# A change to a kernel

A Trainium2 kernel in raw Bass for eight cores. Each change is traced through the code before it is run; then its result is given, and at the end why.

## The inputs

From the reference program:

~~~python
kernel_name = 'mk_recurrent_d1_jaxref_1024_553e65'
def setup_inputs(seed: int = 0):
    np.random.seed(seed)
    _w = jnp.asarray
    def _L0_attn_setup():
        import jax, jax.numpy as jnp
        import numpy as np
        B, T, D = (4, 2048, 1024)
        H, DK = (8, 64)
        EPS = 1e-06
        def _xavier(key, shape):
            fan_in, fan_out = (shape[1], shape[0])
            lim = float(np.sqrt(6.0 / (fan_in + fan_out)))
            return jax.random.uniform(key, shape, jnp.float32, -lim, lim)
        def _phi(u):
            return jax.nn.elu(u) + 1.0
        key = jax.random.key(seed)
        ks = jax.random.split(key, 7)
        x = jax.random.normal(ks[0], (B, T, D), jnp.float32)
        W_Q = _xavier(ks[1], (H * DK, D))
        W_K = _xavier(ks[2], (H * DK, D))
        W_V = _xavier(ks[3], (H * DK, D))
        W_g_w = _xavier(ks[4], (H * DK, D))
        W_g_b = jax.random.normal(ks[5], (H * DK,), jnp.float32) * 0.02
        W_O = _xavier(ks[6], (D, H * DK))
        decay_log = jnp.zeros((H,), jnp.float32)
        return {'x': x, 'W_Q': W_Q, 'W_K': W_K, 'W_V': W_V, 'W_g_w': W_g_w, 'W_g_b': W_g_b, 'W_O': W_O, 'decay_log': decay_log}
    _L0_attn_in = _L0_attn_setup()
    def _L0_ffn_setup():
        import jax, jax.numpy as jnp
        import numpy as np
        import math
        BETA = 0.9
        THRESHOLD = 1.0
        NUM_STEPS = 5
        ALPHA = 2.0
        @jax.custom_vjp
        def spike_fn(u):
            return (u > 0).astype(u.dtype)
        def _spike_fwd(u):
            return (spike_fn(u), u)
        def _spike_bwd(u, g):
            s = jnp.pi / 2.0 * ALPHA * u
            return (g * (ALPHA / 2.0) / (1.0 + s * s),)
        spike_fn.defvjp(_spike_fwd, _spike_bwd)
        key = jax.random.key(seed)
        k1, k2, k3 = jax.random.split(key, 3)
        n_embd = 1024
        x = jax.random.normal(k1, (4, 2048, n_embd), dtype=jnp.float32)
        W_fc = jax.random.normal(k2, (4 * n_embd, n_embd), dtype=jnp.float32) / math.sqrt(n_embd)
        W_proj = jax.random.normal(k3, (n_embd, 4 * n_embd), dtype=jnp.float32) / math.sqrt(4 * n_embd)
        return {'x': x, 'W_fc': W_fc, 'W_proj': W_proj}
    _L0_ffn_in = _L0_ffn_setup()
    _d = {
        "L0_attn_x": _L0_attn_in["x"],
        "L0_attn_W_Q": _L0_attn_in["W_Q"],
        "L0_attn_W_K": _L0_attn_in["W_K"],
        "L0_attn_W_V": _L0_attn_in["W_V"],
        "L0_attn_W_g_w": _L0_attn_in["W_g_w"],
        "L0_attn_W_g_b": _L0_attn_in["W_g_b"],
        "L0_attn_W_O": _L0_attn_in["W_O"],
        "L0_attn_decay_log": _L0_attn_in["decay_log"],
        "L0_ffn_W_fc": _L0_ffn_in["W_fc"],
        "L0_ffn_W_proj": _L0_ffn_in["W_proj"],
    }
    _x0 = _d["L0_attn_x"]
    _d["L0_attn_x"] = jax.random.normal(jax.random.fold_in(jax.random.key(seed), 1), (8, 4096, 1024), dtype=_x0.dtype)
    del _x0
    return _d
~~~

## The kernel

This version passes the check below. Parts that the changes do not touch are left out, as marked.

~~~python
import numpy as np
import ml_dtypes
import concourse.bass as bass
import concourse.mybir as mybir
from concourse.bass_utils import run_bass_kernel_spmd
F32 = mybir.dt.float32
BF16 = mybir.dt.bfloat16
AF = mybir.ActivationFunctionType
ALU = mybir.AluOpType
P = 128
D = 1024
FH = 512
H = 8
DKH = 64
FF = 4096
CH = 128
SW = 4 * CH
NFT = FF // P
EPS_LN = 1e-5
EPS_AT = 1e-6
THS = [0.24419428096993973, 0.4639691338428854, 0.6861859295255306,
       0.9059607823984763, 1.0839784132255623]
def build_program(T):
    NCH = T // CH
    NS = NCH // 4
    NB = 8 * NS
    NG = 16 * NS
    NX0 = min(9, NCH)
    assert T % SW == 0 and NS >= 2
    nc = bass.Bass("TRN2", target_bir_lowering=False)
    def din(name, shape, dt):
        return nc.dram_tensor(name, shape, dt, kind="ExternalInput").ap()
    x_d = din("x_tok", [NCH, P, D], F32)
    wq_d = din("wq", [P, 8 * FH], F32)
    wk_d = din("wk", [P, 8 * FH], F32)
    wv_d = din("wv", [P, 8 * FH], F32)
    wg_d = din("wg", [P, 8 * FH], F32)
    wo_d = din("wo", [P, 4 * D], F32)
    fc_d = din("fc", [P, 8 * FF], F32)
    pj_d = din("pj", [P, 32 * D], F32)
    cb_d = din("cb", [P, 4 * P], BF16)
    cf_d = din("cf", [P, 5], F32)
    cr_d = din("cr", [1, P + H], F32)
    out_d = nc.dram_tensor("out", [NCH, P, D], F32, kind="ExternalOutput").ap()
    xr_s = nc.dram_tensor("xr_s", [NS, P, 8 * SW], BF16, kind="Internal").ap()
    yb_s = nc.dram_tensor("yb_s", [NCH, P, FH], BF16, kind="Internal").ap()
    main = [nc.sbuf_base + (-nc.sbuf_base) % 64, nc.sbuf_usable_end]
    def sb(name, width, dt, region, parts=P):
        nb = (width * (4 if dt == F32 else 2) + 31) // 32 * 32
        off = region[0]
        region[0] += nb
        assert region[0] <= region[1], (name, region)
        return nc.alloc_sbuf_tensor_at(name, [parts, width], dt, offset=off)
    fc = sb("fc_sb", 8 * FF, BF16, main)
    def pj_region(lo, hi):
        return [a_pj + lo * D * 2, a_pj + hi * D * 2]
    a_pj = main[0]
    pj = sb("pj_sb", 32 * D, BF16, main)
    a_q = [main[0], main[0] + 4 * 8 * FH * 2]
    wq = sb("wq_sb", 8 * FH, BF16, main)
    wk = sb("wk_sb", 8 * FH, BF16, main)
    wv = sb("wv_sb", 8 * FH, BF16, main)
    wg = sb("wg_sb", 8 * FH, BF16, main)
    a_wo = [main[0], main[0] + 4 * D * 2]
    wo = sb("wo_sb", 4 * D, BF16, main)
    cb = sb("cb_sb", 4 * P, BF16, main)
    cf = sb("cf_sb", 5, F32, main)
    cr = sb("cr_sb", P + H, F32, pj_region(7, 8), parts=1)
    identb, tsc, zmask, r1t = [cb[:, k * P:(k + 1) * P] for k in range(4)]
    bgh, r127 = cf[:, 0:4], cf[:, 4:5]
    onesr, dls = cr[:, 0:P], cr[:, P:P + H]
    DMASK = sb("DMASK", H * P, BF16, main)
    GQF = sb("GQF", FH, BF16, main)
    dla = sb("dla", H, F32, main, parts=1)
    lgn = sb("lgn", H, F32, main, parts=1)
    NLGB = sb("NLGB", H, F32, main)
    NLGF = sb("NLGF", 4, F32, main)
    G128C = sb("G128C", 4, F32, main)
    KGC = sb("KGC", H, F32, main)
    MHALF = sb("MHALF", 1, F32, main)
    STATS = [sb(f"stats{i}", 8, F32, main) for i in range(4)]
    BN = [sb(f"bn{i}", 12, F32, main) for i in range(2)]
    DN = [sb(f"DN{i}", 8, F32, main) for i in range(2)]
    RC = [sb(f"RC{i}", 8, F32, main) for i in range(2)]
    XR = [None, None]
    XR[(NS + 1) % 2] = sb("XRA", 8 * SW, BF16, pj_region(8, 12))
    a_xb = pj_region(12, 16)
    XB = [sb(f"XB{i}", D, F32, a_wo if i < 2 else a_xb) for i in range(4)]
    a_xn = pj_region(16, 18)
    XN = [sb(f"XN{i}", D, BF16, a_xn) for i in range(2)]
    a_e = pj_region(18, 20)
    E = [sb(f"E{i}", FH, BF16, a_e) for i in range(4)]
    a_vk = pj_region(20, 28)
    V65 = [sb(f"V65_{i}", H * 65, BF16, a_vk) for i in range(8)]
    K2 = [sb(f"K2_{i}", FH, BF16, a_vk) for i in range(2)]
    QG = [sb(f"QG{i}", FH, BF16, a_vk) for i in range(2)]
    SB = sb("SB", 4 * 65, BF16, a_vk)
    SD = sb("SD", 4 * 65, F32, a_vk)
    XR[NS % 2] = XRF0 = sb("XRB", 8 * SW, BF16, pj_region(28, 32))
    a_t1, a_t2 = list(main), list(main)
    QF = [sb(f"QF{i}", 4 * SW, BF16, a_t1) for i in range(2)]
    KF = [sb(f"KF{i}", 4 * SW, BF16, a_t1) for i in range(2)]
    TH = [sb(f"TH{i}", 4 * SW, BF16, a_t1) for i in range(2)]
    AT = [sb(f"AT{i}", 2 * FH, BF16, a_t1) for i in range(2)]
    YN = [sb(f"YN{i}", FH, BF16, a_t1) for i in range(2)]
    YB = [sb(f"YB{i}", FH, BF16, a_t1) for i in range(2)]
    XRF1 = sb("XRF1", 8 * SW, BF16, a_t2)
    YBF = sb("YBF", 4 * SW, BF16, a_t2)
    AC = [sb(f"AC{i}", FH, BF16, a_t2) for i in range(2)]
    TG = [sb(f"TG{i}", FH, BF16, a_t2) for i in range(2)]
    GG = [sb(f"GG{i}", FH, BF16, a_t2) for i in range(2)]
    XO = [sb(f"XO{i}", FH, F32, a_t2) for i in range(3)]
    OT = [sb(f"OT{i}", FH, F32, a_t2) for i in range(3)]
    assert a_t2[0] <= a_t1[0]
    RL = [sb(f"RL{i}", FH, BF16, a_t1) for i in range(2)]
    HF = sb("HF", NFT * SW, BF16, a_q)
    bank = [nc.alloc_psum_tensor(f"pb{i}", [P, FH], F32)[:] for i in range(4)]
    two = [nc.alloc_psum_tensor(f"pb{i}", [P, 2 * FH], F32) for i in (4, 6)]
    bank += [t[:, h * FH:(h + 1) * FH] for t in two for h in range(2)]
    outs8 = two[1][:].rearrange("p (r x) -> p r x", r=2)[:, :, 0:260].rearrange(
        "p r (w e) -> p r w e", e=65)
    TB = bank[3].bitcast(BF16)
    sem = nc.alloc_semaphore
    d_cr, d_cf, d_cb = sem("d_cr"), sem("d_cf"), sem("d_cb")
    d_wq = [sem(f"d_wq{i}") for i in range(4)]
    d_wt = {n: [sem(f"d_{n}{i}") for i in range(2)] for n in ("wk", "wv", "wg", "wo")}
    d_fc = [sem(f"d_fc{j}") for j in range(16)]
    d_pj = [sem(f"d_pj{j}") for j in range(16)]
    d_xb = [sem(f"d_xb{i}") for i in range(4)]
    d_xs = [sem(f"d_xs{i}") for i in range(2)]
    d_ys = [sem(f"d_ys{i}") for i in range(2)]
    d_xt = [sem(f"d_xt{i}") for i in range(2)]
    d_xl, d_yl = sem("d_xl"), sem("d_yl")
    d_xo = [sem(f"d_xo{i}") for i in range(3)]
    d_out = [sem(f"d_out{i}") for i in range(3)]
    p_xt, p_kt, p_sc, p_ca, p_g, p_o, p_st, p_yt, p_lg = [
        sem("p_" + n) for n in ("xt", "kt", "sc", "ca", "g", "o", "st", "yt", "lg")]
    v_bn, v_xr, v_k2, v_at, v_qf, v_kf, v_dn, v_rc, v_yn, v_sb, v_yb, v_su, v_nl = [
        sem("v_" + n) for n in
        ("bn", "xr", "k2", "at", "qf", "kf", "dn", "rc", "yn", "sb", "yb", "su", "nl")]
    a_xn0, a_sum, a_sq, a_rl, a_ex, a_v, a_th, a_su, a_tb = [
        sem("a_" + n) for n in ("xn0", "sum", "sq", "rl", "ex", "v", "th", "su", "tb")]
    g_ve, g_rs, g_nm, g_mean, g_var, g_rstd, g_xn, g_qg, g_sd, g_su = [
        sem("g_" + n) for n in ("ve", "rs", "nm", "mean", "var", "rstd", "xn", "qg", "sd", "su")]
    p_fc, p_pj, p_wo = [sem("p_" + n) for n in ("fc", "pj", "wo")]
    a_rf, a_tg = [sem("a_" + n) for n in ("rf", "tg")]
    v_h, v_ac, v_gg, v_ot, v_end = [sem("v_" + n) for n in ("h", "ac", "gg", "ot", "end")]
# ... lines 148 to 150 left out
    NL, HW = NB - 1, FH // 2
    def lbank(h):
        return bank[(3 + NL % 3, 0)[h]]
    def lhalf(ap, h):
        return ap[:, h * HW:(h + 1) * HW]
    def xtbank(c):
        return bank[3 if c % 2 == 0 else {1: 6, 3: 6, 5: 7, 7: 4}[c]].bitcast(BF16)
    def tok(b, c, n):
        return b[:].rearrange("p (a b) -> p a b", b=SW)[:, 0:n, c % 4 * CH:(c % 4 + 1) * CH]
    def tiles(ap, n, w=P):
        return ap[:, 0:n * w].rearrange("p (a b) -> p a b", b=w)
    KINDS = "qkvg"
    NE = 20
    GORDER = ([(0, kind, i) for kind in KINDS for i in range(4)]
              + [(1, "q", i) for i in range(4)]
              + [(1, kind, i) for i in range(4) for kind in "kvg"]
              + [(s, kind, i) for s in range(2, NS) for i in range(4) for kind in KINDS])
    GBANK0 = (0, 1, 2, 4, 5, 6, 7, 0, 1, 2, 4, 5, 6, 4, 5, 6, 0, 1, 2, 7)
    GNUM = {key: n for n, key in enumerate(GORDER)}
    PORDER = [key for key in GORDER if key[1] in "qk"]
    PNUM = {key: n for n, key in enumerate(PORDER)}
    def gnum(s, kind, i):
        return GNUM[s, kind, i]
    def gbank(g):
        return GBANK0[g] if g < NE else (g - NE) % 3
    def gprev(g):
        for o in range(g - 1, -1, -1):
            if gbank(o) == gbank(g):
                return o
        return None
    def evac(g):
        s, kind, i = GORDER[g]
        return {"q": v_qf, "k": v_kf, "v": a_v, "g": a_th}[kind], 4 * s + i + 1
    def pnum(s, kind, i):
        return PNUM[s, kind, i]
    def pdone(n):
        s, kind, i = PORDER[n]
        return {"q": v_qf, "k": v_kf}[kind], 4 * s + i + 1
    def xn_ready(c):
        return (a_xn0, c + 1) if c < NX0 else (g_xn, c - NX0 + 1)
    ASKED = [0]
    for k in range(4 * (NS - 1)):
        ASKED.append(min(ASKED[-1] + (2 if k >= 4 * (NS - 2) else k % 3 == 1), 16))
    def fbank(f):
        return bank[gbank(NG + f)]
    def out_rows(n, ap):
        return ap[n // 2][:, (n % 2) * FH:(n % 2 + 1) * FH]
    def pe_program(e):
        def xt(c):
            tb = xtbank(c)
            e.wait_ge(*xn_ready(c))
            for k in range(8):
                m = e.transpose(tb[:, k * P:(k + 1) * P], XN[c % 2][:, k * P:(k + 1) * P],
                                identb)
            m.then_inc(p_xt, 1)
        def bank_free(g):
            if gprev(g) is not None:
                e.wait_ge(*evac(gprev(g)))
        def qkg(s, kind, i, lo=0, hi=SW):
            g = gnum(s, kind, i)
            w = {"q": wq, "k": wk, "g": wg}[kind]
            for dk in range(8):
                m = e.matmul(bank[gbank(g)][:, lo:hi],
                             w[:, (i * 8 + dk) * P:(i * 8 + dk + 1) * P],
                             XR[s % 2][:, dk * SW + lo:dk * SW + hi],
                             start=dk == 0, stop=dk == 7)
            if hi == SW:
                m.then_inc(p_g, 1)
        def vgroup(s, i):
            g = gnum(s, "v", i)
            for dk in range(8):
                if s == 0 and i == 0 and dk % 4 == 0:
                    e.wait_ge(d_wt["wv"][dk // 4], 16)
                lo = dk * SW + i * CH
                m = e.matmul(bank[gbank(g)], XR[s % 2][:, lo:lo + CH],
                             wv[:, dk * FH:(dk + 1) * FH], start=dk == 0, stop=dk == 7)
            m.then_inc(p_g, 1)
        def ktr(c):
            kf = tok(KF[c // 4 % 2], c, 4)
            for k in range(4):
                m = e.transpose(TB[:, k * P:(k + 1) * P], kf[:, k, :], identb)
            m.then_inc(p_kt, 1)
        def scores(c):
            kf, qf = tok(KF[c // 4 % 2], c, 4), tok(QF[c // 4 % 2], c, 4)
            for p_ in range(4):
                for r_ in range(2):
                    q0, q1 = r_ * DKH, (r_ + 1) * DKH
                    m = e.matmul(bank[4 + r_][:, p_ * P:(p_ + 1) * P],
                                 kf[q0:q1, p_, :], qf[q0:q1, p_, :],
                                 start=True, stop=True, tile_position=(q0, 0))
            m.then_inc(p_sc, 1)
        def carried(c):
            for p_ in range(4):
                for r_ in range(2):
                    q0, q1 = r_ * DKH, (r_ + 1) * DKH
                    m = e.matmul(bank[6 + r_][:, p_ * 65:(p_ + 1) * 65],
                                 QG[c % 2][q0:q1, p_ * P:(p_ + 1) * P],
                                 SB[q0:q1, p_ * 65:(p_ + 1) * 65],
                                 start=p_ == 0, stop=False, tile_position=(q0, 0))
            m.then_inc(p_ca, 1)
        def outs(c):
            for p_ in range(4):
                for r_ in range(2):
                    h = 2 * p_ + r_
                    m = e.matmul(bank[6 + r_][:, p_ * 65:(p_ + 1) * 65],
                                 AT[c % 2][:, r_ * FH + p_ * P:r_ * FH + (p_ + 1) * P],
                                 V65[c % 8][:, h * 65:(h + 1) * 65], start=False,
                                 stop=p_ == 3)
            m.then_inc(p_o, 1)
        def state(c):
            for p_ in range(4):
                lo = p_ % 2 * 130
                m = e.matmul(bank[6 + p_ // 2][:, lo:lo + 130],
                             K2[c % 2][:, p_ * P:(p_ + 1) * P],
                             V65[c % 8][:, p_ * 130:(p_ + 1) * 130], start=True, stop=True)
            m.then_inc(p_st, 1)
        def ytr(c):
            for k in range(4):
                m = e.transpose(TB[:, k * P:(k + 1) * P], YN[c % 2][:, k * P:(k + 1) * P],
                                identb)
            m.then_inc(p_yt, 1)
        def fcs(f):
            s, ft = f // 32, f % 32
            xr = XRF1 if s else XRF0
            if ft == 0:
                e.wait_ge(d_xl, 16 * (s + 1))
            if f >= 3:
                e.wait_ge(v_h, f - 2)
            else:
                bank_free(NG + f)
            if s == 0 and ft % 2 == 0:
                e.wait_ge(d_fc[ft // 2], 16)
            for dk in range(8):
                m = e.matmul(fbank(f), fc[:, (ft * 8 + dk) * P:(ft * 8 + dk + 1) * P],
                             xr[:, dk * SW:(dk + 1) * SW], start=dk == 0, stop=dk == 7)
            m.then_inc(p_fc, 1)
        def pjs(n, lo=0, hi=NFT):
            s, t, d = n // 8, n % 8 // 2, n % 2
            if lo == 0:
                if n >= 3:
                    e.wait_ge(v_ac, 5 * (n - 3) + 5)
                elif n == 0:
                    e.wait_ge(v_yb, NCH)
                else:
                    e.wait_ge(v_at, NCH)
            for ft in range(lo, hi):
                if n % 8 == 0 and ft in (0, 16):
                    e.wait_ge(v_h, 32 * s + 16 + ft)
                if n == 0 and ft % 2 == 0:
                    e.wait_ge(d_pj[ft // 2], 16)
                m = e.matmul(bank[3 + n % 3],
                             HF[:, ft * SW + t * CH:ft * SW + (t + 1) * CH],
                             pj[:, ft * D + d * FH:ft * D + (d + 1) * FH],
                             start=ft == 0, stop=ft == NFT - 1)
            if hi == NFT:
                m.then_inc(p_pj, 1)
        def pjl(h):
            if h == 0:
                e.wait_ge(v_ac, 5 * (NL - 3) + 5)
            for ft in range(NFT):
                m = e.matmul(lbank(h)[:, 0:HW], HF[:, ft * SW + 3 * CH:ft * SW + 4 * CH],
                             pj[:, ft * D + FH + h * HW:ft * D + FH + (h + 1) * HW],
                             start=ft == 0, stop=ft == NFT - 1)
            m.then_inc(p_pl, 1)
        def wom(n):
            s, t, d = n // 8, n % 8 // 2, n % 2
            if n == 0:
                e.wait_ge(d_wt["wo"][0], 16)
                e.wait_ge(d_wt["wo"][1], 16)
                e.wait_ge(v_sb, 2 * NCH + 1)
            if n % 8 == 0:
                e.wait_ge(d_yl, 16 * (s + 1))
            if n >= 2:
                e.wait_ge(v_ot, n - 1)
            for ft in range(4):
                lo = t * FH + ft * P
                m = e.matmul(bank[6 + n % 2], YBF[:, lo:lo + P],
                             wo[:, ft * D + d * FH:ft * D + (d + 1) * FH],
                             start=ft == 0, stop=ft == 3)
            m.then_inc(p_wo, 1)
# ... lines 331 to 377 left out
        for s in range(1, NS + 1):
            for i in range(4):
                ca = 4 * (s - 1) + i
                def group(kind):
                    if s < NS:
                        bank_free(gnum(s, kind, i))
                        if kind == "v":
                            vgroup(s, i)
                        else:
                            qkg(s, kind, i)
                    else:
                        fcs(4 * i + KINDS.index(kind))
                if s > 1 and s < NS and i == 0:
                    for h in range(2):
                        e.wait_ge(d_xt[h], 16 * (2 * s - 2))
                group("q" if s > 1 else "k")
                if i == 0:
                    e.wait_ge(v_kf, 4 * s)
                if ca:
                    e.wait_ge(v_yb, ca)
                ktr(ca)
                if ca:
                    e.wait_ge(v_at, ca)
                else:
                    e.wait_ge(a_th, 3)
                scores(ca)
                if ca == 0:
                    e.wait_ge(a_th, 4)
                    e.wait_ge(v_qf, 8)
                e.wait_ge(g_qg, ca + 1)
                e.wait_ge(v_sb, 2 * ca + 1)
                carried(ca)
                if s > 1:
                    group("k")
                group("v")
                if i == 0:
                    e.wait_ge(a_v, 4 * s)
                e.wait_ge(v_at, ca + 1)
                outs(ca)
                group("g")
                e.wait_ge(v_yn, ca + 1)
                state(ca)
                e.wait_ge(v_k2, ca + 1)
                ytr(ca)
        for f in range(16, 32):
            fcs(f)
        for s in range(NS):
            for f in range(32 * s, 32 * s + 32):
                if s:
                    fcs(f)
            if s == 0:
                wom(0)
                wom(1)
                pjs(0, 0, 28)
                pjs(1, 0, 28)
                pjs(0, 28)
                pjs(1, 28)
                for n in range(2, 8):
                    pjs(n)
                    wom(n)
            else:
                for n in range(8 * s, min(8 * s + 8, NL)):
                    wom(n)
                    pjs(n)
        for h in range(2):
            pjl(h)
        wom(NL)
    def act_program(e):
        def xnorm0(c):
            if c >= 2:
                e.wait_ge(p_xt, c - 1)
            st = STATS[c % 4]
            e.activation(XN[c % 2][:], XB[c % 4][:], AF.Identity, scale=st[:, 4:5],
                         bias=st[:, 5:6])._wait_ge(g_nm, c + 1).then_inc(a_xn0, 1)
        def lnsum(c):
            e.wait_ge(d_xb[c % 4], 16 * (c // 4 + 1))
            if c < 10:
                e.wait_ge(p_xt, c - 1)
            else:
                e.wait_ge(d_xt[c % 2], 16 * ((c - 8) // 2))
            e.activation(XN[c % 2][:], XB[c % 4][:], AF.Identity,
                         accum_out=STATS[c % 4][:, 0:1]).then_inc(a_sum, 1)
        def lnsq(c):
            e.wait_ge(a_sum, c - NX0 + 1)
            e.wait_ge(g_mean, c - NX0 + 1)
            st = STATS[c % 4]
            e.activation(XN[c % 2][:], XB[c % 4][:], AF.Square, bias=st[:, 1:2],
                         accum_out=st[:, 2:3]).then_inc(a_sq, 1)
        def phi(s, kind, i):
            n, g = pnum(s, kind, i), gnum(s, kind, i)
            ea, eb = E[2 * (n % 2)], E[2 * (n % 2) + 1]
            if n >= 2:
                e.wait_ge(a_ex, n - 1)
            e.activation(ea[:], bank[gbank(g)], AF.Relu, scale=-1.0
                         )._wait_ge(p_g, g + 1).then_inc(a_rl, 1)
            if n >= 2:
                e.wait_ge(*pdone(n - 2))
            e.activation(eb[:], ea[:], AF.Exp, scale=-1.0)._wait_ge(a_rl, n + 1
                                                                     ).then_inc(a_ex, 1)
        def vcopy(s, i):
            c, g = 4 * s + i, gnum(s, "v", i)
            if c >= 8:
                e.wait_ge(p_st, c - 7)
            else:
                e.wait_ge(v_sb, 1)
            v3 = V65[c % 8][:].rearrange("p (h w) -> p h w", w=65)[:, :, 0:DKH]
            e.activation(v3, tiles(bank[gbank(g)], H, DKH), AF.Copy
                         )._wait_ge(p_g, g + 1).then_inc(a_v, 1)
        def gate(s, i):
            g = gnum(s, "g", i)
            if s >= 2 and i == 0:
                e.wait_ge(v_yb, 4 * (s - 1))
            e.activation(TH[s % 2][:, i * SW:(i + 1) * SW], bank[gbank(g)], AF.Tanh,
                         scale=0.5, bias=bgh[:, i:i + 1]
                         )._wait_ge(p_g, g + 1).then_inc(a_th, 1)
        def relu(f):
            e.wait_ge(p_fc, f + 1)
            if f >= 2:
                e.wait_ge(v_h, f - 1)
            e.activation(RL[f % 2][:], fbank(f), AF.Relu).then_inc(a_rf, 1)
        def tanh(n):
            if n >= 2:
                e.wait_ge(v_gg, n - 1)
            e.activation(TG[n % 2][:], AC[n % 2][:], AF.Tanh, scale=0.1
                         )._wait_ge(v_ac, 5 * n + 5).then_inc(a_tg, 1)
# ... lines 503 to 508 left out
        e.wait_ge(v_su, 1)
        e.activation(lgn[:], lgn[:], AF.Ln).then_inc(a_su, 1)
        for c in range(4):
            xnorm0(c)
        for kind in "qk":
            for i in range(4):
                phi(0, kind, i)
        e.wait_ge(v_su, 6)
        e.activation(G128C[:], NLGF[:], AF.Exp, scale=128.0).then_inc(a_tb, 1)
        for h in range(H):
            e.activation(KGC[:, h:h + 1], r127, AF.Exp, scale=NLGB[:, h:h + 1]
                         ).then_inc(a_tb, 1)
        vcopy(0, 0)
        for ft in range(4):
            e.activation(GQF[:, ft * P:(ft + 1) * P], r1t, AF.Exp, scale=NLGF[:, ft:ft + 1]
                         ).then_inc(a_tb, 1)
        vcopy(0, 1)
        vcopy(0, 2)
        for h in range(H):
            o = ((h % 2) * 4 + h // 2) * P
            e.activation(DMASK[:, o:o + P], tsc, AF.Exp, scale=NLGB[:, h:h + 1]
                         ).then_inc(a_tb, 1)
        vcopy(0, 3)
        gate(0, 0)
        xnorm0(4)
        gate(0, 1)
        xnorm0(5)
        gate(0, 2)
        xnorm0(6)
        gate(0, 3)
        xnorm0(7)
        for i in range(4):
            phi(1, "q", i)
        if NX0 > 8:
            xnorm0(8)
        for s in range(1, NS):
            for i in range(4):
                cn = 4 * (s + 1) + i + 1
                if s > 1:
                    phi(s, "q", i)
                if cn < NCH and s > 1:
                    lnsum(cn)
                phi(s, "k", i)
                if cn < NCH and s == 1:
                    lnsum(cn)
                if cn < NCH:
                    lnsq(cn)
                vcopy(s, i)
                gate(s, i)
        for s in range(NS):
            for f in range(32 * s, 32 * s + 32):
                relu(f)
                if s and f % 32 == 4:
                    tanh(8 * s - 1)
            for n in range(8 * s, 8 * s + 7):
                tanh(n)
        e.wait_ge(v_gg, NL - 1)
        for h in range(2):
            e.activation(lhalf(TG[NL % 2], h), lhalf(AC[NL % 2], h), AF.Tanh, scale=0.1
                         )._wait_ge(v_cl, 5 * h + 5).then_inc(a_tl, 1)
    def dve_program(e):
        def bn(c):
            e.wait_ge(d_xb[c % 4], 16 * (c // 4 + 1))
            if c >= 2:
                e.wait_ge(v_bn, 3 * (c - 2) + 3)
            for h in range(2):
                e.bn_stats(out=BN[c % 2][:, 6 * h:6 * h + 6],
                           in_=XB[c % 4][:, h * FH:(h + 1) * FH]).then_inc(v_bn, 1)
            e.bn_aggr(out=STATS[c % 4][:, 1:3],
                      in_=BN[c % 2][:].rearrange("p (h w) -> p h w", w=6)
                      )._wait_ge(v_bn, 3 * c + 2).then_inc(v_bn, 1)
        def xrcopy(c):
            e.tensor_copy(out=tok(XR[c // 4], c, 8), in_=tiles(xtbank(c), 8)
                          )._wait_ge(p_xt, c + 1).then_inc(v_xr, 1)
        def phi(s, kind, i):
            n = pnum(s, kind, i)
            dst = {"q": QF, "k": KF}[kind][s % 2]
            if kind == "q" and i == 0 and s >= 2:
                e.wait_ge(g_qg, 4 * (s - 1))
            e.scalar_tensor_tensor(
                out=dst[:, i * SW:(i + 1) * SW], in0=bank[gbank(gnum(s, kind, i))],
                scalar=0.0, in1=E[2 * (n % 2) + 1][:], op0=ALU.max, op1=ALU.add
                )._wait_ge(a_ex, n + 1).then_inc(pdone(n)[0], 1)
        def k2(c):
            e.tensor_tensor(out=tiles(K2[c % 2], H, DKH), in0=tiles(TB, H, DKH),
                            in1=KGC[:].unsqueeze(2).to_broadcast([P, H, DKH]), op=ALU.mult
                            )._wait_ge(p_kt, c + 1).then_inc(v_k2, 1)
        def att(c):
            e.tensor_tensor(out=AT[c % 2][:], in0=two[0][:], in1=DMASK[:], op=ALU.mult
                            )._wait_ge(p_sc, c + 1).then_inc(v_at, 1)
        def norm(c):
            dn, rc = DN[c % 2][:], RC[c % 2][:]
            e.tensor_scalar_add(out=dn.rearrange("p (r w) -> p r w", r=2).unsqueeze(3),
                                in0=outs8[:, :, :, 64:65], scalar1=2.0 * EPS_AT
                                )._wait_ge(p_o, c + 1).then_inc(v_dn, 1)
            e.reciprocal(out=rc, in_=dn)._wait_ge(v_dn, c + 1).then_inc(v_rc, 1)
            e.tensor_tensor(
                out=YN[c % 2][:].rearrange("p (w r e) -> p r w e", r=2, e=DKH),
                in0=outs8[:, :, :, 0:DKH],
                in1=rc.rearrange("p (r w) -> p r w", r=2).unsqueeze(3).to_broadcast(
                    [P, 2, 4, DKH]), op=ALU.mult)._wait_ge(v_rc, c + 1).then_inc(v_yn, 1)
        def quads(ap):
            return ap.rearrange("p (b j x) -> p b j x", b=2, x=65)
        def sbd(c):
            e.wait_ge(g_sd, c + 1)
            for r_ in range(2):
                q0, q1 = r_ * DKH, (r_ + 1) * DKH
                new = two[1][q0:q1, :].rearrange("p (b x) -> p b x", b=2)[
                    :, :, 0:260].rearrange("p b (j x) -> p b j x", x=130)[
                    :, :, :, r_ * 65:(r_ + 1) * 65]
                e.tensor_tensor(out=quads(SB[q0:q1, :]), in0=new, in1=quads(SD[q0:q1, :]),
                                op=ALU.add)._wait_ge(p_st, c + 1).then_inc(v_sb, 1)
        def ybm(c):
            if c >= 2:
                e.wait_ge(d_ys[c % 2], 16 * (c // 2))
            if c % 4 == 0:
                e.wait_ge(a_th, c + 4)
            e.scalar_tensor_tensor(out=tiles(YB[c % 2], 4), in0=tok(TH[c // 4 % 2], c, 4),
                                   scalar=1.0, in1=tiles(TB, 4), op0=ALU.add, op1=ALU.mult
                                   )._wait_ge(p_yt, c + 1).then_inc(v_yb, 1)
        def hmul(f):
            s, ft = f // 32, f % 32
            if ft == 0:
                if s:
                    e.wait_ge(p_pj, 8 * s)
                else:
                    e.wait_ge(p_g, NG)
            e.tensor_tensor(out=HF[:, ft * SW:(ft + 1) * SW], in0=RL[f % 2][:],
                            in1=fbank(f), op=ALU.mult)._wait_ge(a_rf, f + 1
                                                                ).then_inc(v_h, 1)
        def count(n, k):
            y, ac = bank[3 + n % 3], AC[n % 2]
            if k == 0:
# ... lines 642 to 644 left out
                e.tensor_scalar(out=ac[:], in0=y, scalar1=THS[0], scalar2=1.0,
                                op0=ALU.is_gt, op1=ALU.mult)._wait_ge(p_pj, n + 1
                                                                      ).then_inc(v_ac, 1)
            else:
                e.scalar_tensor_tensor(out=ac[:], in0=y, scalar=THS[k], in1=ac[:],
                                       op0=ALU.is_gt, op1=ALU.add
                                       )._wait_ge(v_ac, 5 * n + k).then_inc(v_ac, 1)
        def gg(n):
            if n >= 2:
                e.wait_ge(v_ot, n - 1)
            e.scalar_tensor_tensor(out=GG[n % 2][:], in0=TG[n % 2][:], scalar=1.0,
                                   in1=AC[n % 2][:], op0=ALU.add, op1=ALU.mult
                                   )._wait_ge(a_tg, n + 1).then_inc(v_gg, 1)
        def ot(n):
            e.wait_ge(v_gg, n + 1)
            if n >= 3:
                e.wait_ge(d_out[n % 3], 16 * (n // 3))
            e.scalar_tensor_tensor(out=OT[n % 3][:], in0=bank[6 + n % 2], scalar=0.1,
                                   in1=GG[n % 2][:], op0=ALU.mult, op1=ALU.mult
                                   )._wait_ge(p_wo, n + 1).then_inc(v_ot, 1)
        e.wait_ge(a_su, 2)
        e.tensor_scalar_add(out=lgn[:], in0=lgn[:], scalar1=1.0).then_inc(v_su, 1)
        e.tensor_scalar(out=dla[:], in0=dls, scalar1=-1.0, scalar2=0.0, op0=ALU.mult,
                        op1=ALU.max).then_inc(v_su, 1)
        bn(0)
        bn(1)
        e.wait_ge(v_su, 2)
        e.wait_ge(a_su, 3)
        e.tensor_tensor(out=lgn[:], in0=lgn[:], in1=dla[:], op=ALU.add).then_inc(v_su, 1)
        xrcopy(0)
        bn(2)
        xrcopy(1)
        bn(3)
        xrcopy(2)
        e.wait_ge(p_lg, 1)
        e.tensor_scalar_mul(out=NLGB[:], in0=bank[7][:, 0:H], scalar1=-1.0).then_inc(v_nl, 1)
        xrcopy(3)
        e.wait_ge(v_nl, 1)
        for r_ in range(2):
            q0, q1 = r_ * DKH, (r_ + 1) * DKH
            e.tensor_copy(out=NLGF[q0:q1, :].unsqueeze(2),
                          in_=NLGB[q0:q1, :].rearrange("p (a b) -> p a b", b=2)[
                              :, :, r_:r_ + 1]).then_inc(v_su, 1)
        e.wait_ge(d_cf, 16)
        e.tensor_scalar_mul(out=bgh, in0=bgh, scalar1=0.5).then_inc(v_su, 1)
        for v in V65:
            e.memset(tiles(v, H, 65)[:, :, 64:65], 2.0)
        e.memset(SB[:], 0.0).then_inc(v_sb, 1)
        for kind in "qk":
            for i in range(4):
                phi(0, kind, i)
        for c in range(4, 6):
            bn(c)
        e.wait_ge(a_tb, 21)
        e.tensor_tensor(out=tiles(DMASK, H), in0=tiles(DMASK, H),
                        in1=zmask.unsqueeze(1).to_broadcast([P, H, P]), op=ALU.mult
                        ).then_inc(v_su, 1)
        xrcopy(4)
        xrcopy(5)
        bn(6)
        bn(7)
        xrcopy(6)
        xrcopy(7)
        if NX0 > 8:
            bn(8)
        for i in range(4):
            phi(1, "q", i)
        e.wait_ge(v_su, 7)
        for s in range(1, NS + 1):
            for i in range(4):
                ca = 4 * (s - 1) + i
                k2(ca)
                att(ca)
                if s == NS:
                    hmul(4 * i)
                elif s > 1:
                    phi(s, "q", i)
                if s < NS:
                    phi(s, "k", i)
                else:
                    hmul(4 * i + 1)
                norm(ca)
                if s == NS:
                    hmul(4 * i + 2)
                sbd(ca)
                ybm(ca)
                if s == NS:
                    hmul(4 * i + 3)
        for f in range(16, 32):
            hmul(f)
        for s in range(NS):
            for f in range(32 * s, 32 * s + 32):
                if s:
# ... lines 738 to 770 left out
    def pool_program(e):
        def scale_bias(c):
            st = STATS[c % 4]
            e.tensor_scalar(out=st[:, 3:4], in0=st[:, 2:3], scalar1=1.0, scalar2=EPS_LN,
                            op0=ALU.mult, op1=ALU.add)._wait_ge(v_bn, 3 * c + 3
                                                                ).then_inc(g_ve, 1)
            e.tensor_tensor(out=st[:, 4:5], in0=st[:, 3:4], in1=MHALF[:], op=ALU.pow
                            )._wait_ge(g_ve, c + 1).then_inc(g_rs, 1)
            e.tensor_scalar(out=st[:, 5:6], in0=st[:, 1:2], scalar1=st[:, 4:5],
                            scalar2=-1.0, op0=ALU.mult, op1=ALU.mult
                            )._wait_ge(g_rs, c + 1).then_inc(g_nm, 1)
        def stats_mean(c):
            st = STATS[c % 4]
            e.tensor_scalar(out=st[:, 1:2], in0=st[:, 0:1], scalar1=-1.0 / D, scalar2=0.0,
                            op0=ALU.mult, op1=ALU.add)._wait_ge(a_sum, c - NX0 + 1
                                                                ).then_inc(g_mean, 1)
        def xnorm(c):
            st = STATS[c % 4]
            e.tensor_scalar(out=st[:, 3:4], in0=st[:, 2:3], scalar1=1.0 / D, scalar2=EPS_LN,
                            op0=ALU.mult, op1=ALU.add)._wait_ge(a_sq, c - NX0 + 1
                                                                ).then_inc(g_var, 1)
            e.tensor_tensor(out=st[:, 4:5], in0=st[:, 3:4], in1=MHALF[:], op=ALU.pow
                            )._wait_ge(g_var, c - NX0 + 1).then_inc(g_rstd, 1)
            e.tensor_scalar(out=XN[c % 2][:], in0=XB[c % 4][:], scalar1=st[:, 1:2],
                            scalar2=st[:, 4:5], op0=ALU.add, op1=ALU.mult
                            )._wait_ge(g_rstd, c - NX0 + 1).then_inc(g_xn, 1)
        def qgm(c):
            if c % 4 == 0:
                e.wait_ge(v_qf, c + 4)
            if c >= 2:
                e.wait_ge(p_ca, c - 1)
            e.tensor_tensor(out=tiles(QG[c % 2], 4), in0=tok(QF[c // 4 % 2], c, 4),
                            in1=tiles(GQF, 4), op=ALU.mult).then_inc(g_qg, 1)
        def sdm(c):
            e.tensor_tensor(out=tiles(SD, 4, 65), in0=tiles(SB, 4, 65),
                            in1=G128C[:].unsqueeze(2).to_broadcast([P, 4, 65]), op=ALU.mult
                            )._wait_ge(v_sb, 2 * c + 1).then_inc(g_sd, 1)
        def wload(buf, src, lo, hi, s):
            e.dma_start(out=buf[:, lo:hi], in_=src[:, lo:hi]).then_inc(s, 16)
        def fload(n):
            if n < 16:
                wload(fc, fc_d, n * 2 * D, (n + 1) * 2 * D, d_fc[n])
            else:
                wload(pj, pj_d, (n - 16) * 2 * D, (n - 15) * 2 * D, d_pj[n - 16])
        e.memset(MHALF[:], -0.5).then_inc(g_su, 1)
        e.wait_ge(g_su, 1)
        e.wait_ge(d_xb[0], 16)
        for i in range(2):
            wload(wq, wq_d, i * D, (i + 1) * D, d_wq[i])
        scale_bias(0)
        scale_bias(1)
        for i in range(2, 4):
            wload(wq, wq_d, i * D, (i + 1) * D, d_wq[i])
        for i in range(2):
            wload(wk, wk_d, i * 2048, (i + 1) * 2048, d_wt["wk"][i])
            scale_bias(2 + i)
        for name, buf, src in (("wv", wv, wv_d), ("wg", wg, wg_d)):
            for i in range(2):
                wload(buf, src, i * 2048, (i + 1) * 2048, d_wt[name][i])
        for c in range(4, NX0):
            scale_bias(c)
        e.wait_ge(a_tb, 21)
        qgm(0)
        for s in range(1, NS):
            for i in range(4):
                ca, cn = 4 * (s - 1) + i, 4 * (s + 1) + i + 1
                sdm(ca)
                qgm(ca + 1)
                if ASKED[ca] < ASKED[ca + 1] and 8 < cn <= NCH:
                    e.wait_ge(d_xt[(cn - 1) % 2], 16 * ((cn - 9) // 2 + 1))
                for n in range(ASKED[ca], ASKED[ca + 1]):
                    fload(n)
                if cn < NCH:
                    stats_mean(cn)
                    xnorm(cn)
        for n in range(ASKED[-1], 20):
            fload(n)
        sdm(NCH - 4)
        e.wait_ge(p_g, NG)
        for i in range(2):
            wload(wo, wo_d, i * 2048, (i + 1) * 2048, d_wt["wo"][i])
        qgm(NCH - 3)
        e.wait_ge(d_xs[(NS - 1) % 2], 16 * ((NS - 1) // 2 + 1))
        fload(16 + 4)
        fload(16 + 5)
        sdm(NCH - 3)
        qgm(NCH - 2)
        for j in range(6, 9):
            fload(16 + j)
        e.wait_ge(v_qf, NCH)
        e.wait_ge(v_kf, NCH)
        fload(16 + 9)
        sdm(NCH - 2)
        qgm(NCH - 1)
        sdm(NCH - 1)
        e.wait_ge(v_yb, NCH)
        for j in range(10, 14):
            fload(16 + j)
        e.wait_ge(p_fc, 32)
        for j in range(14, 16):
            fload(16 + j)
        for n in range(NB - 1):
            e.wait_ge(d_xo[n % 3], 16 * (n // 3 + 1))
            e.tensor_tensor(out=OT[n % 3][:], in0=OT[n % 3][:], in1=XO[n % 3][:],
                            op=ALU.add)._wait_ge(v_ot, n + 1).then_inc(g_ot, 1)
    def sp_program(e):
        def xload(c):
            if c >= 4:
                e.wait_ge(*xn_ready(c - 4))
            e.dma_start(out=XB[c % 4][:], in_=x_d[c]).then_inc(d_xb[c % 4], 16)
        def xturn(c):
            s = c // 4
            e.wait_ge(*xn_ready(c))
            if c % 4 == 0:
                e.wait_ge(p_g, gnum(s - 2, "g", 3) + 1)
                e.wait_ge(d_xs[s % 2], 16 * (s // 2))
            e.dma_start_transpose(out=tok(XR[s % 2], c, 8), in_=XN[c % 2][:]
                                  ).then_inc(d_xt[c % 2], 16)
        def xstore(s):
            if s < 2:
                e.wait_ge(v_xr, 4 * s + 4)
            else:
                for h in range(2):
                    e.wait_ge(d_xt[h], 16 * (2 * s - 2))
            e.dma_start(out=xr_s[s], in_=XR[s % 2][:]).then_inc(d_xs[s % 2], 16)
        def ystore(c):
            e.wait_ge(v_yb, c + 1)
            e.dma_start(out=yb_s[c], in_=YB[c % 2][:]).then_inc(d_ys[c % 2], 16)
        def xrload(s):
            if s >= 2:
                e.wait_ge(p_fc, 32 * s)
            e.wait_ge(d_xs[s % 2], 16 * (s // 2 + 1))
            e.dma_start(out=(XRF1 if s else XRF0)[:], in_=xr_s[s]).then_inc(d_xl, 16)
        def yload(s):
            if s:
                e.wait_ge(p_wo, 8 * s)
            for i in range(2):
                e.wait_ge(d_ys[i], 16 * (2 * s + 2))
            e.dma_start(out=YBF[:].rearrange("p (c x) -> p c x", x=FH),
                        in_=yb_s[4 * s:4 * s + 4].rearrange("c p x -> p c x")
                        ).then_inc(d_yl, 16)
        def xoload(n):
            if n >= 3:
                e.wait_ge(g_ot, n - 2)
            e.dma_start(out=XO[n % 3][:], in_=out_rows(n, x_d)).then_inc(d_xo[n % 3], 16)
        def store(n):
            e.wait_ge(g_ot, n + 1)
            e.dma_start(out=out_rows(n, out_d), in_=OT[n % 3][:]
                        ).then_inc(d_out[n % 3], 16)
        e.dma_start(out=cb[:], in_=cb_d).then_inc(d_cb, 16)
        for c in range(4):
            xload(c)
        e.wait_ge(d_wt["wv"][1], 16)
        for c in range(4, 6):
            xload(c)
        e.wait_ge(d_xb[1], 32)
        for c in range(6, 8):
            xload(c)
        for c in range(8, min(12, NCH)):
            xload(c)
        xstore(0)
        if NCH > 8:
            xturn(8)
        xstore(1)
        for s in range(1, NS + 1):
            for i in range(4):
                c = 4 * (s + 2) + i
                if c < NCH:
                    xload(c)
                if c - 3 < NCH:
                    if ASKED[c - 12] < ASKED[c - 11]:
                        e.wait_ge(d_fc[ASKED[c - 11] - 1], 16)
                    xturn(c - 3)
                if i == 0 and 1 < s < NS:
                    xstore(s)
                ystore(4 * (s - 1) + i)
            if s == max(NS - 2, 1):
                e.wait_ge(p_g, NG - 16)
                e.wait_ge(d_xs[NS % 2], 16 * (NS // 2))
                xrload(0)
        for i in range(2):
            e.wait_ge(d_ys[i], 16 * (NCH // 2))
        xrload(1)
        yload(0)
        for n in range(3):
            xoload(n)
        for s in range(NS):
            if s + 1 < NS and s:
                xrload(s + 1)
            for n in range(8 * s, min(8 * s + 8, NL)):
                store(n)
                if n + 3 < NB:
                    xoload(n + 3)
                if n % 8 == 6 and s + 1 < NS:
                    yload(s + 1)
        for h in range(2):
            e.wait_ge(v_end, h + 1)
            e.dma_start(out=lhalf(out_rows(NL, out_d), h), in_=lhalf(OT[NL % 3], h)
                        ).then_inc(d_ol, 16)
        for i in range(3):
            e.wait_ge(d_out[i], 16 * ((NL - i + 2) // 3))
        e.wait_ge(d_ol, 32)
    with nc.Block() as blk:
        @blk.sync
        def _(e):
            sp_program(e)
        @blk.gpsimd
        def _(e):
            pool_program(e)
        @blk.vector
        def _(e):
            dve_program(e)
        @blk.scalar
        def _(e):
            act_program(e)
        @blk.tensor
        def _(e):
            pe_program(e)
    return nc
def _prep_host(inputs, T):
    nch = T // CH
    x = np.ascontiguousarray(inputs["L0_attn_x"])
    B = x.shape[0]
    def by_ft(w):
        f, d = w.shape
        a = np.asarray(w, np.float32).reshape(f // P, P, d // P, P)
        return np.ascontiguousarray(a.transpose(3, 0, 2, 1).reshape(P, -1))
    def by_row(w):
        a = np.asarray(w, np.float32).T
        d, f = a.shape
        return np.ascontiguousarray(a.reshape(d // P, P, f).transpose(1, 0, 2).reshape(P, -1))
    tt = np.arange(P)
    shared = {
        "wq": by_ft(inputs["L0_attn_W_Q"]), "wk": by_ft(inputs["L0_attn_W_K"]),
        "wv": by_row(inputs["L0_attn_W_V"]), "wg": by_ft(inputs["L0_attn_W_g_w"]),
        "wo": by_row(inputs["L0_attn_W_O"]), "fc": by_ft(inputs["L0_ffn_W_fc"]),
        "pj": by_row(inputs["L0_ffn_W_proj"]),
        "cb": np.concatenate([np.eye(P), np.maximum(tt[None, :] - tt[:, None], 0),
                              tt[None, :] >= tt[:, None],
                              np.broadcast_to(tt[None, :] + 1, (P, P))],
                             axis=1).astype(ml_dtypes.bfloat16),
        "cf": np.concatenate([np.asarray(inputs["L0_attn_W_g_b"], np.float32).reshape(4, P).T,
                              (127 - tt)[:, None].astype(np.float32)], axis=1),
        "cr": np.concatenate([np.ones((1, P), np.float32),
                              np.asarray(inputs["L0_attn_decay_log"], np.float32)
                              .reshape(1, H)], axis=1),
    }
    in_maps = []
    for b in range(B):
        m = {"x_tok": np.ascontiguousarray(x[b].reshape(nch, P, D)).astype(np.float32)}
        m.update(shared)
        in_maps.append(m)
    return in_maps
def kernel(**inputs):
    T = inputs["L0_attn_x"].shape[1]
    B = inputs["L0_attn_x"].shape[0]
    nc = build_program(T)
    in_maps = _prep_host(inputs, T)
    res = run_bass_kernel_spmd(nc, in_maps, core_ids=list(range(B)))
    out = np.stack([res.results[b]["out"].reshape(T, D) for b in range(B)], axis=0)
    return out.astype(np.float32)
~~~

## The check

Each version is built for the chip and then run in the instruction-level simulator with its race detector on. The run must end, and the outputs must be finite and agree with the reference within bounds. A version can fail by a data race, a semaphore race, a deadlock, NaN or inf, wrong values, a read of memory that it has not written, or a refusal by the build. The simulator fills memory that was never written with NaN and refuses most reads of bytes that still belong to an earlier tile. The race detector takes semaphore waits and drains, with what follows from them, as order. Queue order serves between TensorE's matmuls and transposes, except in the row-tile case below; on another engine it does not order a compute instruction's write after an earlier compute instruction's read, whatever the distance. It also counts as data races, when nothing orders them, two engines on one PSUM bank and 32-partition quadrant, reads included; two matmuls from different row tiles of one tiling mode into one bank and quadrant; and two Pool instructions in which different Q7 cores both read or both write the same 16 partitions, the cores being counted from each operand's start partition. A wait on an engine's compute instruction covers its earlier compute instructions. Most reads of SBUF or PSUM bytes last written under another tensor's name are refused, padding included.

## Change 1, to the kernel above

~~~diff
--- before.py
+++ after.py
@@ -111,7 +111,7 @@
     GG = [sb(f"GG{i}", FH, BF16, a_t2) for i in range(2)]
     XO = [sb(f"XO{i}", FH, F32, a_t2) for i in range(3)]
     OT = [sb(f"OT{i}", FH, F32, a_t2) for i in range(3)]
-    assert a_t2[0] <= a_t1[0]
+    assert a_t2[0] <= a_t1[0] and NS % 2 == 0
     RL = [sb(f"RL{i}", FH, BF16, a_t1) for i in range(2)]
     HF = sb("HF", NFT * SW, BF16, a_q)
     bank = [nc.alloc_psum_tensor(f"pb{i}", [P, FH], F32)[:] for i in range(4)]
@@ -190,7 +190,7 @@
         return (a_xn0, c + 1) if c < NX0 else (g_xn, c - NX0 + 1)
     ASKED = [0]
     for k in range(4 * (NS - 1)):
-        ASKED.append(min(ASKED[-1] + (2 if k >= 4 * (NS - 2) else k % 3 == 1), 16))
+        ASKED.append(min(ASKED[-1] + (2 if k >= 4 * (NS - 2) else 1 - k % 2), 20))
     def fbank(f):
         return bank[gbank(NG + f)]
     def out_rows(n, ap):
@@ -426,10 +426,10 @@
                 if s:
                     fcs(f)
             if s == 0:
+                pjs(0, 0, 28)
+                pjs(1, 0, 28)
                 wom(0)
                 wom(1)
-                pjs(0, 0, 28)
-                pjs(1, 0, 28)
                 pjs(0, 28)
                 pjs(1, 28)
                 for n in range(2, 8):
@@ -539,8 +539,6 @@
         xnorm0(7)
         for i in range(4):
             phi(1, "q", i)
-        if NX0 > 8:
-            xnorm0(8)
         for s in range(1, NS):
             for i in range(4):
                 cn = 4 * (s + 1) + i + 1
@@ -549,6 +547,8 @@
                 if cn < NCH and s > 1:
                     lnsum(cn)
                 phi(s, "k", i)
+                if NX0 > 8 and s == 1 and i == 0:
+                    xnorm0(8)
                 if cn < NCH and s == 1:
                     lnsum(cn)
                 if cn < NCH:
@@ -700,8 +700,8 @@
                         in1=zmask.unsqueeze(1).to_broadcast([P, H, P]), op=ALU.mult
                         ).then_inc(v_su, 1)
         xrcopy(4)
+        bn(6)
         xrcopy(5)
-        bn(6)
         bn(7)
         xrcopy(6)
         xrcopy(7)
@@ -809,7 +809,10 @@
             e.dma_start(out=buf[:, lo:hi], in_=src[:, lo:hi]).then_inc(s, 16)
         def fload(n):
             if n < 16:
-                wload(fc, fc_d, n * 2 * D, (n + 1) * 2 * D, d_fc[n])
+                lo, hi = n * 2 * D, (n + 1) * 2 * D
+                e.dma_start(out=fc[:, lo:hi].rearrange("p (a b) -> a p b", a=4),
+                            in_=fc_d[:, lo:hi].rearrange("p (a b) -> a p b", a=4)
+                            ).then_inc(d_fc[n], 16)
             else:
                 wload(pj, pj_d, (n - 16) * 2 * D, (n - 15) * 2 * D, d_pj[n - 16])
         e.memset(MHALF[:], -0.5).then_inc(g_su, 1)
@@ -836,8 +839,6 @@
                 ca, cn = 4 * (s - 1) + i, 4 * (s + 1) + i + 1
                 sdm(ca)
                 qgm(ca + 1)
-                if ASKED[ca] < ASKED[ca + 1] and 8 < cn <= NCH:
-                    e.wait_ge(d_xt[(cn - 1) % 2], 16 * ((cn - 9) // 2 + 1))
                 for n in range(ASKED[ca], ASKED[ca + 1]):
                     fload(n)
                 if cn < NCH:
@@ -904,6 +905,9 @@
         def yload(s):
             if s:
                 e.wait_ge(p_wo, 8 * s)
+            else:
+                e.wait_ge(v_at, NCH - 4)
+                e.wait_ge(v_k2, NCH - 4)
             for i in range(2):
                 e.wait_ge(d_ys[i], 16 * (2 * s + 2))
             e.dma_start(out=YBF[:].rearrange("p (c x) -> p c x", x=FH),
@@ -923,7 +927,7 @@
         e.wait_ge(d_wt["wv"][1], 16)
         for c in range(4, 6):
             xload(c)
-        e.wait_ge(d_xb[1], 32)
+        e.wait_ge(d_xb[0], 32)
         for c in range(6, 8):
             xload(c)
         for c in range(8, min(12, NCH)):
@@ -938,12 +942,12 @@
                 if c < NCH:
                     xload(c)
                 if c - 3 < NCH:
-                    if ASKED[c - 12] < ASKED[c - 11]:
-                        e.wait_ge(d_fc[ASKED[c - 11] - 1], 16)
                     xturn(c - 3)
                 if i == 0 and 1 < s < NS:
                     xstore(s)
                 ystore(4 * (s - 1) + i)
+                if s == NS and i == 0:
+                    yload(0)
             if s == max(NS - 2, 1):
                 e.wait_ge(p_g, NG - 16)
                 e.wait_ge(d_xs[NS % 2], 16 * (NS // 2))
@@ -951,7 +955,6 @@
         for i in range(2):
             e.wait_ge(d_ys[i], 16 * (NCH // 2))
         xrload(1)
-        yload(0)
         for n in range(3):
             xoload(n)
         for s in range(NS):
~~~

### Trace

1. The hunks, with T = 4096, so NCH = 32, NS = 8, NB = 64, NG = 128, NX0 = 9.
 a. The overlay assert gains `NS % 2 == 0`.
 b. `ASKED`: a new pace, cap 20 instead of 16; sets which `fload(n)` Pool issues per chunk.
 c. PE tail: `pjs(0, 0, 28)` and `pjs(1, 0, 28)` move before `wom(0)`, `wom(1)`; banks 3, 4, 6, 7.
 d. ACT: `xnorm0(8)` moves after `phi(1, "k", 0)`; XN[0], STATS[0], a_xn0.
 e. DVE: `bn(6)` moves before `xrcopy(5)`; BN[0], STATS[2], v_bn.
 f. `fload` for n < 16: both sides viewed as `"p (a b) -> a p b", a=4`; fc, d_fc.
 g. Pool: the `d_xt` wait before `fload` is removed.
 h. `yload(0)` gains waits on v_at and v_k2; YBF.
 i. SP: start-up throttle wait goes from d_xb[1] to d_xb[0].
 j. SP: the `d_fc` wait before `xturn` is removed; `yload(0)` moves to s == NS, i == 0.

2. Assert and ASKED. NS is 8, so the assert holds. For k = 0..23, `1 - k % 2` adds one at each even k: 12. Then k = 24..27 give 14, 16, 18, 20. The list has 29 entries, and the loop uses ca up to 27, so `ASKED[28]` = 20 exists. `range(ASKED[-1], 20)` is then empty, so loads 0..19 are each issued once. Loads 16..19 fill pj tiles 0..7. The only earlier tenant there is `cr` in `pj_region(7, 8)`. Its readers feed NLGB and the a_tb activations, and Pool has passed `e.wait_ge(a_tb, 21)`. That line closes it.

3. PE tail. Can `pjs` before `wom` lose an order? `pjs(0)` writes bank 3 after `e.wait_ge(v_yb, NCH)`, which covers the last TB read. `pjs(1)` writes bank 4 after v_at = 32. `pjs(0)`'s HF reads wait on v_h at 16 and 32, and its pj reads wait on d_pj[0..13]. Pool issues chunks up to 13 after v_yb reaches 32, and 14 and 15 after p_fc reaches 32; neither needs `wom`. `wom(0)` still waits on wo, v_sb = 65 and d_yl. DVE's first 32 `hmul` calls do not need p_wo. No cycle appears. Parts of `count` and the later DVE tail are left out; the verdict does not rest on them.

4. ACT move. `xnorm0(8)` waits for p_xt 7 and g_nm 9. It now also follows `phi(1, "k", 0)`, which needs group 20. That group needs bank 0 free, whose prior owner is group 16, v_qf 5, done before DVE's main loop. Does PE need a_xn0 9 first? No: chunk 8 is turned by DMA in SP's `xturn(8)`, and XR[0] is next multiplied at s = 2. ACT's `lnsum(9)` still follows, so Pool's `stats_mean(9)` only arrives later. SP's `xload(12)` waits for a_xn0 9, which arrives. XN[0] is safe under p_xt 7, which covers chunk 6.

5. DVE move. `bn(6)` waits on d_xb[2] = 32. SP issues that load after `xn_ready(2)`, so STATS[2] was read by `xnorm0(2)` before it is overwritten. BN[0] reuse is covered by v_bn = 15 from chunk 4. Nothing in load 6 needs `xrcopy(5)`, and the order of the v_bn increments stays 0..8.

6. SP throttle. `e.wait_ge(d_xb[0], 32)` is met by loads 0 and 4. Load 8 comes later in SP's program, so no third increment can stand in. XB[2] and XB[3] are still guarded inside `xload` by xn_ready. This trip has one meaning for the value.

7. The removed d_xt and d_fc waits. What else did they order? XN reuse at chunk c is ordered by `lnsum`: c = 11 waits on d_xt[1] = 16, which is `xturn(9)`, and Pool's `xnorm` follows through a_sum and a_sq. XR reuse is guarded inside `xturn` by p_g and d_xs. fc shares bytes with no transpose buffer. The Trainium skill says a transpose next to ordinary DMAs needs nothing, while two transposing streams would; only SP transposes here.

8. `yload(0)` early. In bytes from the common base, QF takes 0..8191 and KF[0] takes 8192..12287. In the second layout XRF1 takes 0..8191 and YBF takes 8192..12287, so YBF lies exactly on KF[0]. With NS even, the last superchunk s = 7 uses KF[1]. KF[0]'s last readers are `ktr(27)` and `scores(27)`. `v_k2` = 28 follows p_kt 28, and `v_at` = 28 follows p_sc 28. Both values were reached before SP's preceding `ystore(28)`, so there is no cycle. d_ys = 32 on each parity means chunks 0..3 have landed, since `ybm(4)` and `ybm(5)` themselves waited for that before later stores. No read of KF[0] remains.

9. The new `fload` access. For n = 0, lo = 0 and hi = 2048. `fc[:, 0:2048]` is 128 partitions with a row of 8*FF = 32768 bf16 elements. After `"p (a b) -> a p b"` with a = 4, the destination is [4, 128, 512] with steps 512, 32768 and 1. Dim 0 now steps 512 elements inside a row, and dim 1 steps whole partitions. The DRAM side `fc_d` has no partitions and can take any order, and the cast to bf16 on the Pool queue is allowed.

10. Is that SBUF side legal? The Trainium skill's DMA rules take the partition of an SBUF access pattern from dim 0 alone; a later dim that steps whole partitions is applied inside dim 0's partition row. They add that the back end rejects the plain transposed form (NCC_IBIR661/662), while other forms build and mis-address. This destination has partitions moved out of dim 0 by a plain axis swap, with a non-partition step left in front. Its exemption, a walk through a DGE shape register, does not apply: slices and shape are static.

11. Could a line restore the order? The other reordered transfer, `yload`, uses `"p (c x) -> p c x"` on its SBUF side, so the partition stays first. `fload` has no such final order, and it is called with n = 0 at ca = 0, so every build contains the operand, 16 times. If the build let it through and addressing followed the chip, fc would be filled wrongly and the `fcs` matmuls would read unwritten fc bytes. If a flat reading were used, the same elements would land as before and the result would be right. The pages do not settle which form this build's own check covers.

12. Weighing. The schedule moves, the KF[0] overlay and the removed waits all close. The destination view of `fload` is the one operand that breaks a stated hardware rule, and it is met at build, before any run-time effect. The forecast is a refusal at build, with a pass under flat addressing as the main alternative and unwritten or wrong weights behind it.

Verdict before the run: the build refuses it (chance of passing: 36 in 100).

### Result

The version was refused by the build.

~~~text
AssertionError: Cannot rearrange SBTensorHandle or PSumTensorHandle across different partitions
  line 980, in build_program: @blk.gpsimd
  line 982, in _: pool_program(e)
  line 843, in pool_program: fload(n)
  line 813, in fload: e.dma_start(out=fc[:, lo:hi].rearrange("p (a b) -> a p b", a=4),
~~~

## Trying a fix

Steps 9 and 10 found it: the message's line 813 in `fload` is the `out=` view `"p (a b) -> a p b"` of `fc`, which moves partitions out of dim 0. Both views have to keep `p` first; the printed SBUF views elsewhere, `yload` included, already do.

~~~diff
--- before.py
+++ after.py
@@ -811,6 +811,6 @@
             if n < 16:
                 lo, hi = n * 2 * D, (n + 1) * 2 * D
-                e.dma_start(out=fc[:, lo:hi].rearrange("p (a b) -> a p b", a=4),
-                            in_=fc_d[:, lo:hi].rearrange("p (a b) -> a p b", a=4)
+                e.dma_start(out=fc[:, lo:hi].rearrange("p (a b) -> p a b", a=4),
+                            in_=fc_d[:, lo:hi].rearrange("p (a b) -> p a b", a=4)
                             ).then_inc(d_fc[n], 16)
             else:
~~~

Both sides become [128, 4, 512] and pair the same elements, in one cast transfer that still adds 16 to `d_fc[n]`. No tile size or wait value changes. The refusal hid the rest of the change: the early `yload(0)` over KF[0], the removed waits and the moved `xnorm0(8)`. Their orders close through `v_k2`, `v_at`, `lnsum` and group 20, though left-out lines stay a modest risk, so a pass is expected. Chance of passing: 88 in 100.

The patched version passed the check.

The run confirms that the patched version builds and passes the whole check; it was not run on a chip. The patch cures the fault and gives up only the block-first order of the `fload` transfer. "Both views have to keep `p` first" holds for `fc_d` only because its elements have to pair with the SBUF side's. No run tested the other hunks alone.

## Why change 1 failed

The rule that decides the case is the builder's own, as the message puts it: a `.rearrange` of an `SBTensorHandle` or `PSumTensorHandle`, as `fc` is here in raw Bass, may not move the partition axis. The Trainium skill's DMA page states the matching rule of the chip: the partition of an SBUF-side pattern comes from dim 0 alone. Before the change, `wload` protected these lines, since it slices `buf[:, lo:hi]` with no rearrange.

On a chip. The build refuses this version, so no program exists and nothing reaches a chip.

The trace in hindsight. The forecast was right. Step 10 decided it: "partitions moved out of dim 0 by a plain axis swap". Step 9's shape recounts as [4, 128, 512] with steps 512, 32768 and 1, and step 11's "called with n = 0 at ca = 0" agrees with `ASKED[1]` = 1. Step 11 left open whether the build's own check covers this form, and allowed that a flat reading would give the right result; the message settles it, since the view is refused before any addressing. Step 3 set aside the left-out parts of `count` and the later DVE tail and did not rest on them. The moves that steps 2 to 8 closed also stand in the patched version, which passed with them together.

To carry over. When a change rearranges an SBUF or PSUM tensor, check that the partition axis stays first and whole; in a DMA, give the DRAM side a view that pairs the same elements.
